# A change to a kernel

A Trainium2 kernel in raw Bass. Each change is traced through the code before it is run; then its result is given, and at the end why.

## The inputs

From the reference program:

~~~python
kernel_name = 'mk_sandwich_d1_jaxref_r4_909d2b'
~~~

The reference program's inputs, by name, type and shape:

~~~text
L0_attn_x: float32 [8, 512, 256]
L0_attn_Wqkv: float32 [768, 256]
L0_attn_bqkv: float32 [768]
L0_attn_Wout: float32 [256, 256]
L0_attn_bout: float32 [256]
L0_attn_Wimp: float32 [1, 256]
L0_attn_bimp: float32 [1]
L0_attn_Walpha: float32 [16, 256]
L0_attn_balpha: float32 [16]
L0_attn_spike_threshold: float32 []
L0_attn_log_k: float32 [16]
L0_attn_qk_scale: float32 []
L0_ffn_Wr: float32 [8, 256]
L0_ffn_W1: float32 [8, 256, 1024]
L0_ffn_b1: float32 [8, 1024]
L0_ffn_Wo: float32 [1024, 256]
L0_ffn_bo: float32 [256]
L0_ffn_gamma: float32 [256]
L0_ffn_beta: float32 [256]
~~~

## The kernel

This version passes the check below. Parts that the changes do not touch are left out, as marked.

~~~python
import numpy as np
import concourse.bass as bass
from concourse import mybir
from contextlib import ExitStack
F32 = mybir.dt.float32
BF16 = mybir.dt.bfloat16
I32 = mybir.dt.int32
U32 = mybir.dt.uint32
ALU = mybir.AluOpType
ACT = mybir.ActivationFunctionType
AXX = mybir.AxisListType.X
P = 128
B, T, C = 8, 512, 256
H, D = 16, 16
E, FF = 8, 1024
NT = T // P
CC = C // P
FC = FF // P
TOK = B * T
TILES = TOK // P
HG = 4
G = H // HG
QKV = 3 * C
COLS = QKV + H + 1
NQK = 2 * H
SLOTS = TOK // P + E - 1
BG = 5
NB = 2 * BG
TURNS = -(-SLOTS // NB)
BLOCKS = TURNS * NB
CAPB = TOK // P + 1
ROW = 2 * C + 1
# ... lines 33 to 45 left out
    link(nc.vector.scalar_tensor_tensor(out=t, in0=v, scalar=-0.5, in1=out, op0=ALU.mult, op1=ALU.mult))
    link(nc.vector.tensor_tensor(t, t, out, ALU.mult))
    link(nc.vector.scalar_tensor_tensor(out=out, in0=t, scalar=1.5, in1=out, op0=ALU.add, op1=ALU.mult))
def inverse_sqrt(nc, link, out, v, t):
    inverse_sqrt_guess(nc, link, out, v, t)
    for _ in range(3):
# ... lines 52 to 63 left out
def sandwich_kernel(nc, x, w_all, b_all, wout_t, bout, thr, log_k, qk_scale, wr_t, w1, b1, wo, bo, gamma, beta, out):
    ctx = ExitStack()
    with ctx:
        def sb(name, shape, dt=F32):
            return ctx.enter_context(nc.sbuf_tensor(name, shape, dt))
        s_sent = ctx.enter_context(nc.semaphore("rows_sent"))
        s_pad = ctx.enter_context(nc.semaphore("empty_rows_sent"))
        s_out = ctx.enter_context(nc.semaphore("rows_out"))
        cleared = []
        def sem(name):
            s = ctx.enter_context(nc.semaphore(name))
            cleared.append(s.num)
            return s
        def clear_all():
            assert cleared == list(range(cleared[0], cleared[0] + len(cleared)))
            nc.all_engine_barrier(sems_to_clear=range(cleared[0], cleared[-1] + 1))
        def bc(ap, shape):
            return ap.broadcast_to(shape)
        PSH = ctx.enter_context(nc.psum_tensor("banks", [P, 8 * 512], F32))
        bank = [PSH[:, 512 * i:512 * (i + 1)] for i in range(8)]
        MB, EB, PTB = (0, 1), (2, 3), (4, 5)
        BA, BB = 6, 7
# ... lines 86 to 91 left out
        ball = sb("ball", [P, COLS])
# ... lines 93 to 103 left out
        iota_k = sb("iota_k", [P, BLOCKS])
        iota_cap = sb("iota_cap", [P, E])
        iota_p = sb("iota_p", [P, 1])
        pid_i = sb("pid_i", [P, 1], I32)
        cap_i = sb("cap_i", [P, E], I32)
        fill = sb("fill", [P, ROW])
        base = sb("base", [P, E])
        idcol = sb("idcol", [P, NT], I32)
        xs_d = nc.dram_tensor("xs_scratch", ((E * CAPB + 1) * P, ROW), F32, kind="Internal").ap()
        s_w = sem("weights_loaded")
# ... lines 114 to 116 left out
        s_dve = sem("dve_chain")
        s_pool = sem("pool_chain")
        s_x = sem("x_loaded")
# ... lines 120 to 124 left out
        s_qkv = sem("qkv_biased")
# ... lines 126 to 160 left out
        s_h = sem("h_normalised")
        s_hT = sem("h_transposed")
        s_hTc = sem("hT_copied")
        s_lg = sem("router_logits_ready")
        s_oh = sem("onehot_ready")
# ... lines 166 to 171 stand in the diff
        s_up = sem("expert_up_ready")
# ... lines 173 to 185 stand in the diff
        x_sb = ab("x_sb", [P, NT, C])
        xnT = ab("xnT", [P, CC, T])
        xnT2 = ab("xnT2", [P, CC, T])
        st6 = ab("st6", [P, NT, 6])
        mv = ab("mv", [P, NT, 2])
# ... lines 191 to 193 left out
        qkv = ab("qkv", [P, NT, COLS])
# ... lines 195 to 223 left out
        mx8 = ab("mx8", [P, NT, 8])
        ix8 = ab("ix8", [P, NT, 8], U32)
        exf = ab("exf", [P, NT])
        onehot = ab("onehot", [P, NT, E])
# ... lines 228 to 237 stand in the diff
                    sp.dma_start(wrT[:, c, :], wr_t[c * P:(c + 1) * P, :]).then_inc(s_w, 16)
                sp.dma_start(ball[:, :], b_all.partition_broadcast(P)).then_inc(s_w, 16)
                sp.dma_start(boutB[:, :], bout.partition_broadcast(P)).then_inc(s_w, 16)
                sp.dma_start(thrB[:, :], thr.partition_broadcast(P)).then_inc(s_w, 16)
                sp.dma_start(logk[:, :], log_k.partition_broadcast(P)).then_inc(s_w, 16)
                sp.dma_start(qks[:, :], qk_scale.partition_broadcast(P)).then_inc(s_w, 16)
                sp.wait_ge(s_fillset, 1)
                sp.dma_start(xs_d[E * CAPB * P:(E * CAPB + 1) * P, :], fill[:, :]).then_inc(s_fill, 16)
                sp.wait_ge(s_w, NW)
                sp.wait_ge(s_fill, 16)
            @block.gpsimd
            def _(pool):
                n = [0]
                def link(ins):
                    n[0] += 1
                    ins.then_inc(s_pool, 1)
                    pool.wait_ge(s_pool, n[0])
                nc.gpsimd.memset(fill[:, 0:2 * C], 0.0)
                nc.gpsimd.memset(fill[:, 2 * C:ROW].bitcast(I32), TOK).then_inc(s_fillset, 1)
# ... lines 257 to 260 left out
                nc.gpsimd.affine_select(out=ident[:, :], in_=ident[:, :], compare_op=ALU.not_equal, fill=1.0,
                                        base=0, pattern=[[-1, P]], channel_multiplier=1)
                nc.gpsimd.affine_select(out=ident_bf[:, :], in_=ident_bf[:, :], compare_op=ALU.not_equal, fill=1.0,
                                        base=0, pattern=[[-1, P]], channel_multiplier=1)
                nc.gpsimd.affine_select(out=mask_bf[:, :], in_=mask_bf[:, :], compare_op=ALU.is_ge, fill=MASKED,
                                        base=0, pattern=[[-1, P]], channel_multiplier=1)
                nc.gpsimd.affine_select(out=lower[:, :], in_=ones[:, :], compare_op=ALU.is_gt, fill=0.0,
                                        base=0, pattern=[[1, P]], channel_multiplier=-1)
# ... lines 269 to 278 left out
            def _(act):
                nc.scalar.preload_act_table_set("natural_log_exp_and_others")
                act.wait_ge(s_w, NW)
                nc.scalar.activation(safe[:, :], qks[:, :], ACT.Exp, scale=-1.0).then_inc(s_act, 1)
                act.wait_ge(s_dve, 2)
                nc.scalar.activation(lk2[:, :], gcoef[:, :], ACT.Exp, scale=-1.0).then_inc(s_act, 1)
                act.wait_ge(s_act, 2)
                nc.scalar.activation(gcoef[:, :], lk2[:, :], ACT.Ln, bias=1.0).then_inc(s_act, 1)
            @block.vector
            def _(dve):
                n = [0]
                def link(ins):
                    n[0] += 1
                    ins.then_inc(s_dve, 1)
                    dve.wait_ge(s_dve, n[0])
                for t in (*tokE, *tokM):
                    nc.vector.memset(t[:, :, :, :], 0.0)
                for i in range(2):
                    nc.vector.memset(Qz[i][:, :, :], 0.0)
                for i in range(G):
                    last = nc.vector.memset(vaug[i][:, :, :, :], 0.0)
                link(last)
                for i in range(G):
                    nc.vector.memset(vaug[i][:, :, :, D:D + 1], 1.0)
                dve.wait_ge(s_w, NW)
                link(nc.vector.scalar_tensor_tensor(out=gcoef[:, :], in0=logk[:, :], scalar=-1.0, in1=logk[:, :],
                                                    op0=ALU.mult, op1=ALU.max))
                dve.wait_ge(s_act, 1)
                link(nc.vector.tensor_scalar(safe[:, :], safe[:, :], 1.0, None, ALU.add))
                link(nc.vector.reciprocal(safe[:, :], safe[:, :]))
                link(nc.vector.tensor_scalar(safe[:, :], safe[:, :], 1.5, None, ALU.mult))
                dve.wait_ge(s_act, 3)
                link(nc.vector.scalar_tensor_tensor(out=lk2[:, :], in0=logk[:, :], scalar=0.0, in1=gcoef[:, :],
                                                    op0=ALU.max, op1=ALU.add))
                link(nc.vector.tensor_scalar(lk2[:, :], lk2[:, :], 1e-6, None, ALU.add))
# ... lines 314 to 323 stand in the diff
        E_LAG = 4
        F_LAG = 4
        S_LAG = 5
        P_LAG = 6
        X_LAG = 7
        K_LAG = 8
        PREP_AT = {6: 1, 15: 2, 25: 3, 36: G}
        BUILD_AT = {0: 1, 3: 2, 7: 3, 33: G}
# ... lines 332 to 337 stand in the diff
            def done(u, lag):
                if u < 0 and not prev:
                    return 0
                return max(u + lag + 1, 0) if prev else u + 1
            def finished(g):
                return g + 1 + (1 if prev else 0)
            def unit_of(k):
                g, unit = UNITS[k % NU]
                return g, unit
# ... lines 347 to 353 stand in the diff
                @block.vector
                def _(dve):
                    n = [0]
                    def link(ins):
                        n[0] += 1
                        ins.then_inc(s_dve, 1)
                        dve.wait_ge(s_dve, n[0])
                    def row_stats(rows_of):
# ... lines 362 to 367 left out
                        nc.vector.tensor_scalar(vare[:, :], mv[:, :, 1], 1e-5, None, ALU.add).then_inc(s_var, 1)
# ... lines 369 to 371 left out
                    def normalise(dst_of, rows_of, signal):
                        for j in range(NT):
                            last = nc.vector.tensor_scalar(dst_of(j), rows_of(j), mv[:, j, 0:1], rstd[:, j:j + 1],
                                                           ALU.subtract, ALU.mult)
                        last.then_inc(signal, 1)
                    def distance(u):
                        if done(u, T_LAG) > 0:
                            dve.wait_ge(s_t, done(u, T_LAG))
                        nc.vector.scalar_tensor_tensor(out=cR[u % RC][:, :], in0=yR[u % RY][:, :], scalar=YMIN,
                                                       in1=cR[u % RC][:, :], op0=ALU.max, op1=ALU.mult).then_inc(s_f, 1)
# ... lines 382 to 391 left out
                    def keep_probsT(u):
# ... lines 393 to 397 left out
                        src = bank[PTB[u % 2]]
# ... lines 399 to 408 left out
                    def heads(g):
                        dve.wait_ge(s_ovT, finished(g))
                        if g == 0 and tail:
                            dve.wait_ge(s_yT, CC)
# ... lines 413 to 417 left out
                        dst = ytok[:, :, c:c + HG * D].rearrange("p t (h d) -> p t h d", h=HG)
                        nc.vector.tensor_tensor(dst, v[:, :, :, 0:D], bc(rs[:, :, :].unsqueeze(3), [P, NT, HG, D]),
                                                ALU.mult).then_inc(s_ytok, 1)
# ... lines 421 to 423 left out
                    def tail_bias():
                        dve.wait_ge(s_o, NT)
                        nc.vector.tensor_tensor(ob[:, :, :], PSH[:, 512 * BA:512 * (BA + 2)].rearrange(
                            "p (t c) -> p t c", t=NT), bc(boutB[:, :].unsqueeze(1), [P, NT, C]),
                            ALU.add).then_inc(s_or, 1)
# ... lines 429 to 454 left out
                    def tail_slots():
# ... lines 456 to 461 left out
                        link(nc.vector.tensor_tensor(base[:, :], run[:, NT - 1, :], tot[:, NT - 1, :], ALU.add))
                        link(nc.vector.tensor_tensor(run[:, :, :], run[:, :, :], rank, ALU.add))
                        link(nc.vector.tensor_tensor(run[:, :, :], run[:, :, :], onehot[:, :, :], ALU.mult))
                        link(nc.vector.reduce_sum(posf[:, :], run[:, :, :], AXX))
                        nc.vector.tensor_copy(pos[:, :], posf[:, :]).then_inc(s_pos, 1)
                        dve.wait_ge(s_id, 1)
# ... lines 468 to 474 stand in the diff
                        normalise(x_of, x_of, s_xn)
                    def head_bias(j):
                        dve.wait_ge(s_proj, j + 1)
# ... lines 478 to 485 stand in the diff
                        link(nc.vector.reciprocal(ez[:, :, :], ez[:, :, :]))
                        if units:
                            dve.wait_ge(s_ga, 1)
                        nc.vector.tensor_scalar(spike_next[:, :], ez[:, :, H], thrB[:, 0:1], None, ALU.is_gt)
                        nc.vector.tensor_tensor(ga_next[:, :, :], ez[:, :, 0:H],
                                                bc(gcoef[:, :].unsqueeze(1), [P, NT, H]), ALU.mult)
# ... lines 492 to 517 left out
                    def head_times():
                        link(nc.vector.tensor_tensor(t2, r, r, ALU.mult))
                        nc.vector.tensor_copy(ratio[:, :, 0:H], r[:, :, 0:H])
                        nc.vector.tensor_scalar(ratio[:, :, H:NQK], r[:, :, H:NQK], -1.0, None,
                                                ALU.mult).then_inc(s_ratio, 1)
                        link(nc.vector.tensor_tensor(t2, t2, sp2, ALU.mult))
                        nc.vector.tensor_scalar(t2, t2, 1.0, None, ALU.add).then_inc(s_tsq, 1)
                    def head_times2():
                        dve.wait_ge(s_tguess, 1)
                        inverse_sqrt_step(nc, link, i2, t2, z)
                        nc.vector.tensor_tensor(time_[:, :, :], t2, i2, ALU.mult).then_inc(s_stats, 1)
# ... lines 529 to 582 left out
                def _(act):
                    def copy_operands_qe(g):
# ... lines 585 to 593 left out
                        nc.scalar.copy(KE[i][:, :], bank[BB]).then_inc(s_evac, 1)
                    def copy_operands_m(g):
                        act.wait_ge(s_tokT, 3 * preps.index(g) + 3)
                        nc.scalar.copy(KM[g % 2][:, :], bank[BA]).then_inc(s_evac, 1)
# ... lines 598 to 620 left out
                    def copy_pv(g):
# ... lines 622 to 624 left out
                        nc.scalar.copy(ov[:, :], bank[BB]).then_inc(s_ov, 1)
                    def copy_transposed(dst, ready, done_):
                        for c in range(CC):
                            act.wait_ge(ready, c + 1)
                            nc.scalar.copy(dst[:, c, :], bank[BA + c]).then_inc(done_, 1)
                    n = [0]
                    def guess_inverse_sqrt(out, v, signal):
# ... lines 632 to 634 left out
                        nc.scalar.activation(out, out, ACT.Exp, scale=-0.5).then_inc(signal, 1)
# ... lines 636 to 680 left out
                def _(pool):
# ... lines 682 to 686 left out
                    def build_q(g):
                        hq = slice(g % G * HG, (g % G + 1) * HG)
                        q, dst = part(0, g), tokQ[g % 2]
# ... lines 690 to 697 left out
                    def build_k(g):
# ... lines 699 to 701 left out
                        nc.gpsimd.tensor_tensor(tokM[g % 2][:, :, :, D + 1:2 * D], kk[:, :, :, 1:D],
                                                bc(ratio[:, :, hk].unsqueeze(3), S1), ALU.mult).then_inc(s_tok, 1)
                    def build_v(g):
# ... lines 705 to 714 left out
                        nc.gpsimd.tensor_copy(vaug[g % G][:, :, :, 0:D], part(2 * C, g)).then_inc(s_v, 1)
                    def difference(u):
                        if done(u, W_LAG) > 0:
                            pool.wait_ge(s_b, done(u, W_LAG))
                        nc.gpsimd.tensor_tensor(cR[u % RC][:, :], yR[u % RY][:, :], cR[u % RC][:, :],
                                                ALU.subtract).then_inc(s_d, 1)
# ... lines 721 to 729 left out
                    for k in range(NU):
                        if units and k == T_LAG:
# ... lines 732 to 734 left out
                            nc.gpsimd.tensor_scalar(gaF[:, :, :], ga_next[:, :, :], FC0, 0.0, ALU.mult,
                                                    ALU.add).then_inc(s_ga, 1)
# ... lines 737 to 741 left out
                        if tail and k == 3:
                            nc.gpsimd.tensor_copy(xrow[:, :, 2 * C].bitcast(I32), idcol[:, :]).then_inc(s_id, 1)
                        if tail and k == 17:
                            pool.wait_ge(s_on, 1)
                            pool.wait_ge(s_xr, 16)
                            nc.gpsimd.tensor_tensor(xrow[:, :, 0:C], xrow[:, :, 0:C], ob[:, :, :],
                                                    ALU.add).then_inc(s_x1, 1)
                        if tail and k == 36:
                            pool.wait_ge(s_pos, 1)
                            pool.wait_ge(s_h, 1)
                            pool.wait_ge(s_id, 1)
                            for j in range(NT):
                                pool.indirect_dma_start(
                                    out=xs_d, out_offset=bass.IndirectOffsetOnAxis(ap=pos[:, j:j + 1], axis=0),
                                    in_=xrow[:, j, :], in_offset=None).then_inc(s_sent, 16)
# ... lines 757 to 763 left out
                def _(pe):
# ... lines 765 to 769 left out
                    def transpose_operands_qe(g):
# ... lines 771 to 774 left out
                        if g == 1 and head:
                            pe.wait_ge(s_xnT, CC)
                        if g == 2 and tail:
                            pe.wait_ge(s_or, 1)
                        if g in (3, G) and head:
                            pe.wait_ge(s_qkv, NT)
                        if g >= 3 and units:
                            pe.wait_ge(s_ytok, finished(g - 3))
                        if g == G and tail:
                            pe.wait_ge(s_pos, 1)
# ... lines 785 to 800 left out
                    def dots(u):
# ... lines 802 to 804 left out
                        for h, t, off, w in unit:
                            dst = bank[EB[u % 2]]
# ... lines 807 to 836 left out
                    def transpose_values(g):
# ... lines 838 to 840 left out
                        if g == 2 and tail:
                            pe.wait_ge(s_pos, 1)
# ... lines 843 to 846 left out
                    def transpose_rows(rows_of, signal):
                        for c in range(CC):
# ... lines 849 to 851 left out
                            last.then_inc(signal, 1)
                    def project_out():
                        pe.wait_ge(s_yTc, CC)
# ... lines 855 to 860 left out
                    def route():
                        pe.wait_ge(s_hTc, CC)
# ... lines 863 to 867 left out
                    def rank():
                        pe.wait_ge(s_oh, 1)
                        oh = onehot[:, :, :].rearrange("p i e -> p (i e)")
                        nc.tensor.matmul(bank[BA][:, 64:64 + NT * E], lower[:, :], oh, start=True, stop=True)
                        nc.tensor.matmul(bank[BA][:, 128:128 + NT * E], ones[:, :], oh, start=True,
                                         stop=True).then_inc(s_rank, 1)
                    def project(j):
# ... lines 875 to 883 stand in the diff
                        last.then_inc(s_proj, 1)
                    for k in range(NU):
                        if units:
                            lorentz(k)
# ... lines 888 to 926 left out
        turn(0, units=True, head=True, tail=False)
# ... lines 928 to 930 left out
        turn(B, units=False, head=False, tail=True)
        actx.close()
        woS = sb("woS", [P, FC, C])
        boB = sb("boB", [P, C])
        gaB = sb("gaB", [P, C])
        beB = sb("beB", [P, C])
        block_row = sb("block_row", [P, BLOCKS], I32)
        block_expert = sb("block_expert", [P, BLOCKS], I32)
        cnt = sb("cnt", [P, E])
        cnt_i = sb("cnt_i", [P, E], I32)
        nblk = sb("nblk", [P, E])
        ends = [sb(f"ends{i}", [P, E]) for i in range(2)]
        cmp = sb("cmp", [P, BLOCKS, E])
        ebf = sb("ebf", [P, BLOCKS])
# ... lines 945 to 999 stand in the diff
        out_v = out.rearrange("b t c -> (b t) c")
        hrow = [sb(f"hrow{i}", [P, C]) for i in range(RW)]
        xrows = [sb(f"xrows{i}", [P, C]) for i in range(NB)]
        xids = [sb(f"xids{i}", [P, 1]) for i in range(NB)]
        hb = [sb(f"hb{i}", [P, C]) for i in range(RW)]
        w1S = [sb(f"w1S{i}", [P, CC, FF]) for i in range(RW)]
# ... lines 1006 to 1008 left out
        acc = [sb(f"acc{i}", [P, BG, C]) for i in range(2)]
        res = [sb(f"res{i}", [P, BG, C]) for i in range(2)]
        ids = [sb(f"ids{i}", [P, BG], I32) for i in range(2)]
        e6 = sb("e6", [P, BG, 6])
        emv = sb("emv", [P, BG, 2])
        ers = sb("ers", [P, BG])
        eva = sb("eva", [P, BG])
        etm = sb("etm", [P, BG])
# ... lines 1017 to 1027 stand in the diff
                return max(u + lag + 1, 0) if prev else u + 1
            def group_at(k, after):
                for g in range(2):
                    at = NORM_AT[g] + after
                    if at == k and units or at == k + NB and prev:
                        return g
                return None
            def groups_done(g, after, here):
                at = NORM_AT[g] + after
                if at < NB <= NORM_AT[g] + here:
                    return 0
                steps = [NORM_AT[x] + after for x in range(2)]
                return sum(1 for x in steps if x % NB <= at % NB and (prev if x >= NB else units))
            with nc.Block() as block:
                @block.sync
                def _(sp):
                    def load_weights(u):
                        i = u % RW
                        if done(u - RW, UP_LAG) > 0:
                            sp.wait_ge(s_up, done(u - RW, UP_LAG))
                            sp.wait_ge(s_gelu, 2 * done(u - RW, UP_LAG))
                        e = sp.value_load(block_expert[0:1, bass.ds(it * NB + u, 1)], min_val=0, max_val=E - 1)
                        sp.dma_start(w1S[i][:, :, :], w1_v[bass.ds(e, 1)].rearrange("o p c f -> p (o c) f")
                                     ).then_inc(s_w1[i], 16)
                        with nc.allow_non_contiguous_dma("an expert's bias, a column per chunk"):
                            sp.dma_start(b1S[i][:, :], b1_v[bass.ds(e, 1)].rearrange("o p f -> p (o f)")
                                         ).then_inc(s_w1[i], 16)
                    def load_rows(u):
                        i = u % RW
                        if done(u - RW, ROWS_LAG) > 0:
                            sp.wait_ge(s_ehT, done(u - RW, ROWS_LAG))
                            sp.wait_ge(s_hb, done(u - RW, ROWS_LAG))
                        at = sp.value_load(block_row[0:1, bass.ds(it * NB + u, 1)], min_val=0, max_val=E * CAPB)
                        sp.dma_start(hrow[i][:, :], xs_v[bass.ds(at, 1), :, C:2 * C].rearrange("o p c -> p (o c)")
# ... lines 1062 to 1068 stand in the diff
                                     ).then_inc(s_rows[i], 16)
# ... lines 1070 to 1085 stand in the diff
                    n = [0]
                    def link(ins):
# ... lines 1088 to 1094 stand in the diff
                        for j in range(BG):
                            last = nc.vector.bn_aggr(emv[:, j, :], e6[:, j, :])
                        link(last)
                        link(nc.vector.tensor_scalar(eva[:, :], emv[:, :, 1], eps, None, ALU.add))
                        inverse_sqrt(nc, link, ers[:, :], eva[:, :], etm[:, :])
# ... lines 1100 to 1130 stand in the diff
                        act.wait_ge(s_ehT, done(u, ROWS_LAG))
                        if done(u - 2, UP_LAG) > 0:
                            act.wait_ge(s_up, done(u - 2, UP_LAG))
                        nc.scalar.copy(hnT[u % 2][:, :, :],
                                       bank[6 + u % 2][:, 0:CC * P].rearrange("p (c q) -> p c q", c=CC)
                                       ).then_inc(s_ehTc, 1)
                    def gelu(u):
                        i = u % RW
                        act.wait_ge(s_up, done(u, UP_LAG))
                        if u >= 0:
                            act.wait_ge(s_w1[i], 32 * (u // RW + 1))
                        if done(u - 2, DOWN_LAG) > 0:
                            act.wait_ge(s_down, done(u - 2, DOWN_LAG))
                        for half in range(2):
                            for f in range(half * FC // 2, (half + 1) * FC // 2):
                                at = 1024 * (u % 2) + P * f
                                last = nc.scalar.activation(hid[u % 2][:, f, :], PSH[:, at:at + P], ACT.Gelu,
                                                            bias=b1S[i][:, f:f + 1])
                            last.then_inc(s_gelu, 1)
                    for k in range(NB):
                        if now(k, ROWS_LAG):
                            copy_hT(k - ROWS_LAG)
                        if now(k, UP_LAG):
                            gelu(k - UP_LAG)
                @block.tensor
                def _(pe):
                    def turn_rows(u):
                        if u >= 0:
                            pe.wait_ge(s_hrow[u % RW], 16 * (u // RW + 1))
                        if done(u - 2, ROWS_LAG) > 0:
                            pe.wait_ge(s_ehTc, done(u - 2, ROWS_LAG))
# ... lines 1162 to 1165 left out
                    def up(u):
                        i = u % RW
                        if done(u, ROWS_LAG) > 0:
                            pe.wait_ge(s_ehTc, done(u, ROWS_LAG))
# ... lines 1170 to 1179 left out
                    def down(u):
                        if done(u - 2, DOWN_LAG) > 0:
                            pe.wait_ge(s_sum, done(u - 2, DOWN_LAG))
                        if done(u, UP_LAG) > 0:
                            pe.wait_ge(s_gelu, 2 * done(u, UP_LAG))
                        for f in range(FC):
# ... lines 1186 to 1191 stand in the diff
                        if now(k, ROWS_LAG):
                            turn_rows(k - ROWS_LAG)
                        if now(k, DOWN_LAG):
# ... lines 1195 to 1205 stand in the diff
                        if done(u - RW, DOWN_LAG) > 0:
# ... lines 1207 to 1244 stand in the diff
            expert_turn(it, units=True, prev=True)
        expert_turn(TURNS, units=False, prev=True)
def kernel(**inputs):
    import numpy as _np
    import concourse.bacc as _bacc
# ... lines 1250 to 1281 left out
~~~

## The check

Each version is built for the chip and then run in the instruction-level simulator with its race detector on. The run must end, and the outputs must be finite and agree with the reference within bounds. A version can fail by a data race, a semaphore race, a deadlock, NaN or inf, wrong values, a read of memory that it has not written, or a refusal by the build. The simulator fills memory that was never written with NaN and refuses most reads of bytes that still belong to an earlier tile.

## Change 1, to the kernel above

~~~diff
--- before.py
+++ after.py
@@ -166,6 +166,7 @@
         s_rank = sem("ranks_ready")
         s_pos = sem("slots_ready")
         s_id = sem("numbers_ready")
+        s_tab = sem("block_table_ready")
         s_hb = sem("expert_h_biased")
         s_ehT = sem("expert_h_transposed")
         s_ehTc = sem("expert_hT_copied")
@@ -173,13 +174,14 @@
         s_gelu = sem("gelu_ready")
         s_down = sem("expert_down_ready")
         s_sum = sem("down_read")
-        s_n1 = sem("first_norm_ready")
-        s_gb = sem("gamma_beta_ready")
-        s_n2 = sem("second_norm_ready")
         s_res = sem("expert_rows_ready")
         s_hrow = [sem(f"expert_h_loaded_{i}") for i in range(RW)]
         s_rows = [sem(f"rows_loaded_{i}") for i in range(NB)]
         s_w1 = [sem(f"expert_loaded_{i}") for i in range(RW)]
+        x_v = x.rearrange("b (t p) c -> b p t c", p=P)
+        def batch_of(b):
+            one = x_v[b:b + 1] if isinstance(b, int) else x_v[bass.ds(b, 1)]
+            return one.rearrange("o p t c -> p (o t) c")
         actx = ExitStack()
         def ab(name, shape, dt=F32):
             return actx.enter_context(nc.sbuf_tensor(name, shape, dt))
@@ -228,10 +230,11 @@
         run = ab("run", [P, NT, E])
         posf = ab("posf", [P, NT])
         pos = ab("pos", [P, NT], I32)
-        NW = 16 * (3 * CC + 5)
+        NW = 16 * (3 * CC + 6)
         with nc.Block() as block:
             @block.sync
             def _(sp):
+                sp.dma_start(x_sb[:, :, :], batch_of(0)).then_inc(s_w, 16)
                 for c in range(CC):
                     sp.dma_start(wall[:, c, :], w_all[c * P:(c + 1) * P, :]).then_inc(s_w, 16)
                     sp.dma_start(woutT[:, c, :], wout_t[c * P:(c + 1) * P, :]).then_inc(s_w, 16)
@@ -314,10 +317,6 @@
                 link(nc.vector.reciprocal(lk2[:, :], lk2[:, :]))
                 link(nc.vector.tensor_scalar(gcoef[:, :], lk2[:, :], -FSCALE, None, ALU.mult))
         clear_all()
-        x_v = x.rearrange("b (t p) c -> b p t c", p=P)
-        def batch_of(b):
-            one = x_v[b:b + 1] if isinstance(b, int) else x_v[bass.ds(b, 1)]
-            return one.rearrange("o p t c -> p (o t) c")
         W_LAG = 1
         D_LAG = 2
         T_LAG = 3
@@ -332,6 +331,7 @@
         def turn(b, units, head, tail):
             preps = (list(range(1, G)) if units else []) + ([G] if head else [])
             prev = tail
+            proj_bank = [BA if units else 2 * ((j + NT - 1) % NT) for j in range(NT)]
             HEAD_NORM, TAIL_NORM, TAIL_NORM2 = 1, 1 + head, 2 + head
             def now(k, lag):
                 return units if k >= lag else prev
@@ -347,7 +347,7 @@
             with nc.Block() as block:
                 @block.sync
                 def _(sp):
-                    if head:
+                    if head and units:
                         sp.dma_start(x_sb[:, :, :], batch_of(b + 1)).then_inc(s_x, 16)
                     if tail:
                         sp.dma_start(xrow[:, :, 0:C], batch_of(b - 1)).then_inc(s_xr, 16)
@@ -468,7 +468,8 @@
                         nc.vector.tensor_scalar(idcol[:, :], idcol[:, :], float(T), None, ALU.add)
                     x_of = lambda j: x_sb[:, j, :]
                     def head_stats():
-                        dve.wait_ge(s_x, 16)
+                        if units:
+                            dve.wait_ge(s_x, 16)
                         row_stats(x_of)
                     def head_norm():
                         row_scale(HEAD_NORM)
@@ -478,8 +479,8 @@
                         if units and j == 0:
                             dve.wait_ge(s_tok, 6 * (G - 1))
                             dve.wait_ge(s_v, G - 1)
-                        nc.vector.tensor_tensor(qkv[:, j, :], PSH[:, 512 * BA:512 * BA + COLS], ball[:, :],
-                                                ALU.add).then_inc(s_qkv, 1)
+                        nc.vector.tensor_tensor(qkv[:, j, :], PSH[:, 512 * proj_bank[j]:512 * proj_bank[j] + COLS],
+                                                ball[:, :], ALU.add).then_inc(s_qkv, 1)
                     def head_gates():
                         dve.wait_ge(s_ez, 1)
                         link(nc.vector.tensor_scalar(ez[:, :, :], ez[:, :, :], 1.0, None, ALU.add))
@@ -875,9 +876,9 @@
                         pe.wait_ge(s_xnT, CC)
                         if j == 0 and units:
                             pe.wait_ge(s_ytok, finished(0))
-                        if j >= 1:
+                        if j >= 1 and units:
                             pe.wait_ge(s_qkv, j)
-                        for dst, c0, c1 in ((BA, 0, 512), (BB, 512, COLS)):
+                        for dst, c0, c1 in ((proj_bank[j], 0, 512), (proj_bank[j] + 1, 512, COLS)):
                             for c in range(CC):
                                 last = nc.tensor.matmul(bank[dst][:, 0:c1 - c0], xnT[:, c, j * P:(j + 1) * P],
                                                         wall[:, c, c0:c1], start=(c == 0), stop=(c == CC - 1))
@@ -945,55 +946,6 @@
         stf = sb("stf", [P, BLOCKS])
         pad_f = sb("pad_f", [P, E])
         pad_i = sb("pad_i", [P, E], I32)
-        with nc.Block() as block:
-            @block.sync
-            def _(sp):
-                sp.dma_start(woS[:, :, :], wo.rearrange("(f p) c -> p f c", p=P)).then_inc(s_w, 16)
-                for dst, src in ((boB, bo), (gaB, gamma), (beB, beta)):
-                    sp.dma_start(dst[:, :], src.partition_broadcast(P)).then_inc(s_w, 16)
-                sp.wait_ge(s_w, 64)
-            @block.vector
-            def _(dve):
-                n = [0]
-                def link(ins):
-                    n[0] += 1
-                    ins.then_inc(s_dve, 1)
-                    dve.wait_ge(s_dve, n[0])
-                link(nc.vector.tensor_scalar(pad_f[:, :], base[:, :], iota_p[:, 0:1], None, ALU.add))
-                nc.vector.tensor_copy(pad_i[:, :], pad_f[:, :]).then_inc(s_pos, 1)
-                link(nc.vector.scalar_tensor_tensor(out=cnt[:, :], in0=base[:, :], scalar=float(P - 1),
-                                                    in1=iota_cap[:, :], op0=ALU.add, op1=ALU.subtract))
-                link(nc.vector.tensor_copy(cnt_i[:, :], cnt[:, :]))
-                link(nc.vector.tensor_scalar(cnt_i[:, :], cnt_i[:, :], 7, None, ALU.logical_shift_right))
-                link(nc.vector.tensor_copy(nblk[:, :], cnt_i[:, :]))
-                link(nc.vector.tensor_copy(ends[0][:, :], nblk[:, :]))
-                a, z, s = 0, 1, 1
-                while s < E:
-                    nc.vector.tensor_copy(ends[z][:, 0:s], ends[a][:, 0:s])
-                    link(nc.vector.tensor_tensor(ends[z][:, s:E], ends[a][:, s:E], ends[a][:, 0:E - s], ALU.add))
-                    a, z, s = z, a, 2 * s
-                link(nc.vector.tensor_tensor(cmp[:, :, :], bc(ends[a][:, :].unsqueeze(1), [P, BLOCKS, E]),
-                                             bc(iota_k[:, :].unsqueeze(2), [P, BLOCKS, E]), ALU.is_le))
-                link(nc.vector.reduce_sum(ebf[:, :], cmp[:, :, :], AXX))
-                link(nc.vector.tensor_tensor(cmp[:, :, :], cmp[:, :, :],
-                                             bc(nblk[:, :].unsqueeze(1), [P, BLOCKS, E]), ALU.mult))
-                link(nc.vector.reduce_sum(stf[:, :], cmp[:, :, :], AXX))
-                link(nc.vector.tensor_tensor(stf[:, :], iota_k[:, :], stf[:, :], ALU.subtract))
-                link(nc.vector.scalar_tensor_tensor(out=stf[:, :], in0=ebf[:, :], scalar=float(E), in1=stf[:, :],
-                                                    op0=ALU.is_lt, op1=ALU.mult))
-                link(nc.vector.scalar_tensor_tensor(out=stf[:, :], in0=ebf[:, :], scalar=float(CAPB), in1=stf[:, :],
-                                                    op0=ALU.mult, op1=ALU.add))
-                nc.vector.tensor_copy(block_row[:, :], stf[:, :])
-                link(nc.vector.tensor_scalar(ebf[:, :], ebf[:, :], float(E - 1), None, ALU.min))
-                link(nc.vector.tensor_copy(block_expert[:, :], ebf[:, :]))
-            @block.gpsimd
-            def _(pool):
-                pool.wait_ge(s_pos, 1)
-                for e in range(E):
-                    pool.indirect_dma_start(out=xs_d, out_offset=bass.IndirectOffsetOnAxis(ap=pad_i[:, e:e + 1], axis=0),
-                                            in_=fill[:, :], in_offset=None).then_inc(s_pad, 16)
-                pool.wait_ge(s_pad, 16 * E)
-        clear_all()
         w1_v = w1.rearrange("e (c p) f -> e p c f", p=P)
         b1_v = b1.rearrange("e (f p) -> e p f", p=P)
         xs_v = xs_d.rearrange("(k p) c -> k p c", p=P)
@@ -1017,11 +969,12 @@
         ROWS_LAG = 2
         UP_LAG = 3
         DOWN_LAG = 4
-        RES_LAG = BG
+        RES_LAG = 3
         NORM_AT = (BG - 1 + DOWN_LAG, NB - 1 + DOWN_LAG)
         def expert_turn(it, units, prev):
+            spare = 0 if units else BLOCKS - SLOTS
             def now(k, lag):
-                return units if k >= lag else prev
+                return units if k >= lag else prev and k - lag < -spare
             def done(u, lag):
                 if u < 0 and not prev:
                     return 0
@@ -1062,7 +1015,7 @@
                                      ).then_inc(s_hrow[i], 16)
                     def load_residual(u):
                         i = u % NB
-                        if u >= 0 and prev:
+                        if u >= BG and prev:
                             sp.wait_ge(s_res, 1)
                         at = sp.value_load(block_row[0:1, bass.ds(it * NB + u, 1)], min_val=0, max_val=E * CAPB)
                         sp.dma_start(xrows[i][:, :], xs_v[bass.ds(at, 1), :, 0:C].rearrange("o p c -> p (o c)")
@@ -1070,16 +1023,24 @@
                         with nc.allow_non_contiguous_dma("a number per row"):
                             sp.dma_start(xids[i][:, :], xs_v[bass.ds(at, 1), :, 2 * C:ROW].rearrange("o p c -> p (o c)")
                                          ).then_inc(s_rows[i], 16)
+                    if not prev:
+                        sp.dma_start(woS[:, :, :], wo.rearrange("(f p) c -> p f c", p=P)).then_inc(s_w, 16)
+                        for dst, src in ((boB, bo), (gaB, gamma), (beB, beta)):
+                            sp.dma_start(dst[:, :], src.partition_broadcast(P)).then_inc(s_w, 16)
+                        sp.wait_ge(s_tab, 1)
                     for k in range(NB):
                         if units:
+                            load_weights(k)
+                            if not prev and k == 0:
+                                sp.wait_ge(s_pad, 16 * E)
                             load_rows(k)
-                            load_weights(k)
                         if now(k, RES_LAG):
                             load_residual(k - RES_LAG)
                     if units:
                         for i in range(RW):
                             sp.wait_ge(s_hrow[i], 16 * (NB // RW))
                             sp.wait_ge(s_w1[i], 32 * (NB // RW))
+                        for i in range(NB - RES_LAG):
                             sp.wait_ge(s_rows[i], 32)
                 @block.vector
                 def _(dve):
@@ -1088,7 +1049,35 @@
                         n[0] += 1
                         ins.then_inc(s_dve, 1)
                         dve.wait_ge(s_dve, n[0])
-                    def normalise(a, eps, signal):
+                    def block_table():
+                        link(nc.vector.tensor_scalar(pad_f[:, :], base[:, :], iota_p[:, 0:1], None, ALU.add))
+                        nc.vector.tensor_copy(pad_i[:, :], pad_f[:, :]).then_inc(s_pos, 1)
+                        link(nc.vector.scalar_tensor_tensor(out=cnt[:, :], in0=base[:, :], scalar=float(P - 1),
+                                                            in1=iota_cap[:, :], op0=ALU.add, op1=ALU.subtract))
+                        link(nc.vector.tensor_copy(cnt_i[:, :], cnt[:, :]))
+                        link(nc.vector.tensor_scalar(cnt_i[:, :], cnt_i[:, :], 7, None, ALU.logical_shift_right))
+                        link(nc.vector.tensor_copy(nblk[:, :], cnt_i[:, :]))
+                        link(nc.vector.tensor_copy(ends[0][:, :], nblk[:, :]))
+                        a, z, s = 0, 1, 1
+                        while s < E:
+                            nc.vector.tensor_copy(ends[z][:, 0:s], ends[a][:, 0:s])
+                            link(nc.vector.tensor_tensor(ends[z][:, s:E], ends[a][:, s:E], ends[a][:, 0:E - s], ALU.add))
+                            a, z, s = z, a, 2 * s
+                        link(nc.vector.tensor_tensor(cmp[:, :, :], bc(ends[a][:, :].unsqueeze(1), [P, BLOCKS, E]),
+                                                     bc(iota_k[:, :].unsqueeze(2), [P, BLOCKS, E]), ALU.is_le))
+                        link(nc.vector.reduce_sum(ebf[:, :], cmp[:, :, :], AXX))
+                        link(nc.vector.tensor_tensor(cmp[:, :, :], cmp[:, :, :],
+                                                     bc(nblk[:, :].unsqueeze(1), [P, BLOCKS, E]), ALU.mult))
+                        link(nc.vector.reduce_sum(stf[:, :], cmp[:, :, :], AXX))
+                        link(nc.vector.tensor_tensor(stf[:, :], iota_k[:, :], stf[:, :], ALU.subtract))
+                        link(nc.vector.scalar_tensor_tensor(out=stf[:, :], in0=ebf[:, :], scalar=float(E), in1=stf[:, :],
+                                                            op0=ALU.is_lt, op1=ALU.mult))
+                        link(nc.vector.scalar_tensor_tensor(out=stf[:, :], in0=ebf[:, :], scalar=float(CAPB), in1=stf[:, :],
+                                                            op0=ALU.mult, op1=ALU.add))
+                        nc.vector.tensor_copy(block_row[:, :], stf[:, :])
+                        link(nc.vector.tensor_scalar(ebf[:, :], ebf[:, :], float(E - 1), None, ALU.min))
+                        nc.vector.tensor_copy(block_expert[:, :], ebf[:, :]).then_inc(s_tab, 1)
+                    def normalise(a, eps):
                         for j in range(BG):
                             last = nc.vector.bn_stats(e6[:, j, :], a[:, j, :])
                         link(last)
@@ -1100,31 +1089,44 @@
                         for j in range(BG):
                             last = nc.vector.tensor_scalar(a[:, j, :], a[:, j, :], emv[:, j, 0:1], ers[:, j:j + 1],
                                                            ALU.subtract, ALU.mult)
-                        last.then_inc(signal, 1)
+                        link(last)
                     def add_down(u):
                         g, j = u % NB // BG, u % BG
                         dve.wait_ge(s_down, done(u, DOWN_LAG))
                         if done(u, ROWS_LAG) > 0:
                             dve.wait_ge(s_hb, done(u, ROWS_LAG))
-                        if u >= 0 and j == 0 and prev:
-                            dve.wait_ge(s_res, g + 1)
+                        if u >= 0 and j == 0 and g == 1 and prev:
+                            dve.wait_ge(s_res, 1)
                         nc.vector.tensor_tensor(acc[g][:, j, :], bank[4 + u % 2][:, 0:C], hb[u % RW][:, :],
                                                 ALU.add).then_inc(s_sum, 1)
                     def first_norm(g):
-                        u = (g + 1) * BG - 1
-                        dve.wait_ge(s_sum, done(u if NORM_AT[g] < NB else u - NB, DOWN_LAG))
-                        normalise(acc[g], 1e-12, s_n1)
+                        u = (g + 1) * BG - 1 if NORM_AT[g] < NB else -1 - spare
+                        dve.wait_ge(s_sum, done(u, DOWN_LAG))
+                        a = acc[g][:, :, :]
+                        normalise(acc[g], 1e-12)
+                        link(nc.vector.tensor_tensor(a, a, bc(gaB[:, :].unsqueeze(1), [P, BG, C]), ALU.mult))
+                        link(nc.vector.tensor_tensor(a, a, bc(beB[:, :].unsqueeze(1), [P, BG, C]), ALU.add))
                     def second_norm(g):
-                        if groups_done(g, 2, 3) > 0:
-                            dve.wait_ge(s_gb, groups_done(g, 2, 3))
-                        normalise(acc[g], 1e-5, s_n2)
+                        normalise(acc[g], 1e-5)
+                        blocks = range(BG - (spare if g == 1 else 0))
+                        for j in blocks:
+                            i = g * BG + j
+                            if g == 0 or i - NB + RES_LAG >= 0:
+                                dve.wait_ge(s_rows[i], 32)
+                            nc.vector.tensor_tensor(res[g][:, j, :], acc[g][:, j, :], xrows[i][:, :], ALU.add)
+                        for j in blocks:
+                            last = nc.vector.tensor_copy(ids[g][:, j:j + 1], xids[g * BG + j][:, :].bitcast(I32))
+                        last.then_inc(s_res, 1)
+                    if not prev:
+                        block_table()
+                        dve.wait_ge(s_w, 64)
                     for k in range(NB):
                         if now(k, DOWN_LAG):
                             add_down(k - DOWN_LAG)
                         if group_at(k, 0) is not None:
                             first_norm(group_at(k, 0))
-                        if group_at(k, 3) is not None:
-                            second_norm(group_at(k, 3))
+                        if group_at(k, 1) is not None:
+                            second_norm(group_at(k, 1))
                 @block.scalar
                 def _(act):
                     def copy_hT(u):
@@ -1186,6 +1188,8 @@
                             last = nc.tensor.matmul(bank[4 + u % 2][:, 0:C], hid[u % 2][:, f, :], woS[:, f, :],
                                                     start=(f == 0), stop=(f == FC - 1))
                         last.then_inc(s_down, 1)
+                    if not prev:
+                        pe.wait_ge(s_w, 64)
                     for k in range(NB):
                         if now(k, UP_LAG):
                             up(k - UP_LAG)
@@ -1195,11 +1199,6 @@
                             down(k - DOWN_LAG)
                 @block.gpsimd
                 def _(pool):
-                    n = [0]
-                    def link(ins):
-                        n[0] += 1
-                        ins.then_inc(s_pool, 1)
-                        pool.wait_ge(s_pool, n[0])
                     def add_bias(u):
                         if u >= 0:
                             pool.wait_ge(s_hrow[u % RW], 16 * (u // RW + 1))
@@ -1207,38 +1206,28 @@
                             pool.wait_ge(s_sum, done(u - RW, DOWN_LAG))
                         nc.gpsimd.tensor_tensor(hb[u % RW][:, :], hrow[u % RW][:, :], boB[:, :],
                                                 ALU.add).then_inc(s_hb, 1)
-                    def gamma_beta(g):
-                        a = acc[g][:, :, :]
-                        if groups_done(g, 0, 2) > 0:
-                            pool.wait_ge(s_n1, groups_done(g, 0, 2))
-                        link(nc.gpsimd.tensor_tensor(a, a, bc(gaB[:, :].unsqueeze(1), [P, BG, C]), ALU.mult))
-                        nc.gpsimd.tensor_tensor(a, a, bc(beB[:, :].unsqueeze(1), [P, BG, C]), ALU.add).then_inc(s_gb, 1)
                     def send(g):
-                        if groups_done(g, 3, 4) > 0:
-                            pool.wait_ge(s_n2, groups_done(g, 3, 4))
-                        for i in range(g * BG, (g + 1) * BG):
-                            if NORM_AT[g] - NB + 4 >= RES_LAG:
-                                pool.wait_ge(s_rows[i], 32)
-                        for j in range(BG):
-                            nc.gpsimd.tensor_tensor(res[g][:, j, :], acc[g][:, j, :], xrows[g * BG + j][:, :], ALU.add)
-                        for j in range(BG):
-                            last = nc.gpsimd.tensor_copy(ids[g][:, j:j + 1], xids[g * BG + j][:, :].bitcast(I32))
-                        last.then_inc(s_res, 1)
-                        pool.wait_ge(s_res, groups_done(g, 4, 4))
-                        for j in range(BG):
+                        if groups_done(g, 1, 2) > 0:
+                            pool.wait_ge(s_res, groups_done(g, 1, 2))
+                        for j in range(BG - (spare if g == 1 else 0)):
                             pool.indirect_dma_start(
                                 out=out_v, out_offset=bass.IndirectOffsetOnAxis(ap=ids[g][:, j:j + 1], axis=0),
                                 in_=res[g][:, j, :], in_offset=None, bounds_check=TOK - 1,
                                 oob_is_err=False).then_inc(s_out, 16)
+                    if not prev:
+                        pool.wait_ge(s_pos, 1)
+                        for e in range(E):
+                            pool.indirect_dma_start(
+                                out=xs_d, out_offset=bass.IndirectOffsetOnAxis(ap=pad_i[:, e:e + 1], axis=0),
+                                in_=fill[:, :], in_offset=None).then_inc(s_pad, 16)
+                        pool.wait_ge(s_w, 64)
                     for k in range(NB):
-                        if group_at(k, 4) is not None:
-                            send(group_at(k, 4))
+                        if group_at(k, 2) is not None:
+                            send(group_at(k, 2))
                         if now(k, ROWS_LAG):
                             add_bias(k - ROWS_LAG)
-                        if group_at(k, 2) is not None:
-                            gamma_beta(group_at(k, 2))
                     if prev:
-                        pool.wait_ge(s_out, it * (16 * NB))
+                        pool.wait_ge(s_out, it * (16 * NB) - 16 * spare)
             clear_all()
         expert_turn(0, units=True, prev=False)
         with nc.Fori(1, TURNS) as it:
~~~

### Trace

1. The diff in order.
- New semaphore `s_tab`; `s_n1`, `s_gb`, `s_n2` dropped; `x_v`/`batch_of` moved up.
- `NW` gains 16, and batch 0's `x_sb` load joins the setup.
- `proj_bank` spreads the projections of a turn without units over PSUM banks; the `s_x` load and wait and the `s_qkv` wait then apply only with `units`.
- The table/padding block moves into `expert_turn(0)`: `woS`, `boB`, `gaB`, `beB`, `pad_i`, `block_row`, `block_expert`, with `s_w`, `s_pos`, `s_pad`, `s_tab`.
- `RES_LAG` goes 5 to 3; `spare` skips block 39; `load_residual` waits from `u >= BG`.
- Gamma/beta and the `res`/`ids` writes go from GpSimd to VectorE; the second norm is at +1 and the send at +2.

2. Setup. Three loads per `c` with CC=2 make 6, then `ball`, `boutB`, `thrB`, `logk`, `qks` make 5, plus `x_sb` makes 12. `NW = 16 * (3*2 + 6)` = 192, so the counts agree. `batch_of` is defined before its use, and `x_sb` is complete at `sp.wait_ge(s_w, NW)`, before the barrier in `clear_all()`.

3. Projection banks without units. j=0 gives 2*3=6, j=1 gives 0, j=2 gives 2, j=3 gives 4. The pairs are 6/7, 0/1, 2/3 and 4/5, all disjoint. COLS = 768+17 = 785 fits in 1024 columns. Does PE collide with the reader? VectorE reads pair j after `s_proj >= j+1`, while PE writes another pair. Banks 6/7 also hold the transposes; `pe.wait_ge(s_xnT, CC)` precedes the first write. With units all j use BA and `s_qkv` still gates. The rest of the prologue is left out.

4. Table block inside turn 0. VectorE writes `pad_f` (linked), then `pad_i` with `s_pos`; Pool waits `s_pos >= 1` and scatters eight times. SP waits `s_tab >= 1` before `value_load`. `block_row` is written before `block_expert`, whose copy carries `s_tab`, on a strict FIFO engine with a linked instruction between. `load_rows(0)` comes after `sp.wait_ge(s_pad, 16 * E)` = 128, so no row read passes the padding. Weights and biases: 4 loads give 64, awaited by VectorE, PE and Pool. That also orders the increments before the clear.

5. Residual loads. Turn 0: `load_residual(0..6)` at k=3..9. Turn 1: u=-3,-2,-1 fill slots 7, 8, 9 at k=0..2, then u=0..6. SP awaits slots 0..6 at the end. `second_norm(1)` at k=4 awaits slots with i-10+3 >= 0, that is 7, 8, 9; slots 5 and 6 were awaited by SP in the turn before. Overwriting slot 5 at k=8 follows `s_res >= 1`, signalled at VectorE's k=4. Slots 0..4 had their reader at k=9 of the last turn, behind the barrier. Inputs are ordered.

6. Could SP's `s_res` wait at k=8 cycle? It needs VectorE through k=4, whose `add_down(0)` needs down(0), up(0) and the first loads, all issued by SP earlier. It needs `s_rows[7..9]` from SP k=0..2. There is no path back to k=8.

7. Last turn, `spare` = 40-39 = 1. For DOWN_LAG 4 the units are -4, -3, -2, since -1 < -1 is false. `first_norm(1)` uses u=-2, `done(-2,4)` = 3, matching three additions. Row 4 of `acc[1]` holds finite old data and is not sent. Four residual slots, 5..8, are read; 7 and 8 come at k=0,1. `s_out` expects 640-16 = 624 = 39*16, and the sends total 39. The counts agree.

8. Norm schedule: NORM_AT = (8, 13). Group 0: first norm k=8, second k=9, send at step 10, which is k=0 of the next turn. Group 1: first k=3, second k=4, send k=5, all in the next turn. `groups_done(0,1,2)`: 9 < 10 <= 10 returns 0, so the send relies on the barrier. `groups_done(1,1,2)`: steps 9 and 14, with 14%10=4, count 1; Pool waits `s_res >= 1`, the increment of k=4. The reads of `res` after their writes are covered.

9. Does the write of `res` after its earlier send have cover? Turn 1, group 0:
- Pool k=0: `indirect_dma_start(... ap=ids[0][:, j:j+1] ... in_=res[0][:, j, :])` five times, each with `then_inc(s_out, 16)`.
- VectorE k=9 of the same turn: `nc.vector.tensor_tensor(res[g][:, j, :], acc[g][:, j, :], xrows[i][:, :], ALU.add)` with g=0, then the `ids[0]` copies.
The only shown wait on `s_out` is Pool's `pool.wait_ge(s_out, it * (16 * NB) - 16 * spare)`, after Pool's whole loop. VectorE's waits in turn 1 are `s_down`, `s_hb`, `s_sum`, `s_res`, `s_rows` and its own link; none depends on `s_out`.

10. Is there an indirect order? `s_hb` comes from Pool's `add_bias`, issued after the sends, but that proves only that the DMAs were issued. The Trainium skill's DMA page says a DMA's data is known complete only at its full semaphore count, and that descriptor completion is separate from the issuing queue. SP's loads and PE's matmuls wait on nothing from `s_out`. The barrier after the turn comes later than k=9. So the DMA reads of `res[0]` and the VectorE overwrite lie in one turn without an edge.

11. Was this covered before the change? Group 0's addition was at 8+4=12, k=2 of the next turn, just before its own send; the next rewrite was a turn later, past the `s_out` wait. The move of the write to k=9 puts it in the turn whose k=0 holds the old send. The wait stayed in place while the write crossed to the other side of it.

12. Group 1: written at k=4, sent at k=5, next written in the following turn after the end wait. That one holds. Turn 0 has no earlier send, so the first conflict is in `Fori` trip it=1, repeated in trips 2 and 3.

13. Other moved accesses. `acc[1]` is rewritten by `add_down(5)` at k=9 after `s_res >= 1`; `acc[0]` is rewritten in the next turn. Each norm stage on `acc` is linked. The new VectorE operands are fp32 in SBUF, or an int32 bitcast copy, and legal.

14. Weighing: counts, banks, table and padding hold. The unordered pair on `res[0]` and `ids[0]` exists on every schedule as a missing edge, although in time the sends would usually be finished long before k=9, so values would probably be right. A race detector that follows semaphores should report a data race in the first looped expert turn.

Verdict before the run: it fails with a data race (chance of passing: 13 in 100).

### Result

The version failed with a data race.

~~~text
RaceCondition: Single-core race (core 0)
WRITE(res0) without proper synchronization with prior op READ(res0) that updates rows_out to 16, but this WRITE only waited on rows_out >= 0. The prior op is SDMA packets on SWDGE queue 0 (qPoolDynamic) engines 0,1,2,3,4,5,6,7,8,9,10,11,12,13,14,15 (#40 on engine 0).
Prior Instruction I-9271 :  PL DMACopy out=[dt.float32@out_x_set:[[256, 4096], [1, 256]]] in=[dt.float32@res0_set:[[1280, 128], [1, 256]], dt.int32@ids0_set:[[5, 128], [1, 1]], R[Pool_val_4095_9269]] queue=qPoolDynamic mode=Copy oob_is_err=False cce_op=AluOpType.bypass single_packet=False ant_dge_precooked=False  update:S[rows_out]+=16
Current Instruction I-8797 : DVE TensorTensor wait:S[rows_loaded_0]>=32 out=[dt.float32@res0_set:[[1280, 128], [1, 256]]] in=[dt.float32@acc0_set:[[1280, 128], [1, 256]], dt.float32@xrows0_set:[[256, 128], [1, 256]]] op=AluOpType.add 
~~~

## Trying a fix

Steps 9 to 11 found this race. `I-9271` is Pool's `send(0)` reading `res0`, with `rows_out` (`s_out`) rising by 16; `I-8797` is VectorE's addition in `second_norm(0)`, waiting on `rows_loaded_0` only. The same order is missing for `ids0`. A full `s_out` count must precede both overwrites.

~~~diff
--- before.py
+++ after.py
@@ -1225,8 +1225,8 @@
                         if group_at(k, 2) is not None:
                             send(group_at(k, 2))
+                        if prev and k == BG + ROWS_LAG:
+                            pool.wait_ge(s_out, it * (16 * NB) - 16 * spare)
                         if now(k, ROWS_LAG):
                             add_bias(k - ROWS_LAG)
-                    if prev:
-                        pool.wait_ge(s_out, it * (16 * NB) - 16 * spare)
             clear_all()
         expert_turn(0, units=True, prev=False)
~~~

Pool now waits at k=7, after both sends and before `add_bias(5)`. VectorE's `add_down(5)` at k=9 waits for `s_hb` 8, which that bias raises, so the writes of `res[0]` and `ids[0]` follow all sends. The total stays 160 per turn and 624 at the end. `send(1)` needs only VectorE's k=4, so no cycle appears. The risks are a fault hidden behind the first one and a detector that does not carry the order through `s_hb`; the barrier already needs such carrying. Chance of passing: 86 in 100.

The patched version passed the check.

The run confirms the cause and that the order through `s_hb` is followed; the patched version was not run on a chip. It cures the race: Pool reaches `add_bias(5)` only after `s_out` is complete, and VectorE waits for that bias. It gives up the overlap of Pool's biases from k=7 on with sends still in flight, including `send(1)`, which `res[0]` does not need. The one wait also covers `ids[0]`, whose race no message reports.

## Why change 1 failed

The deciding rule is the Trainium skill's, on its DMA page: only the full completion count shows that a DMA has finished, so a compute engine may rewrite the DMA's source buffer only when ordered after it. Before the change, the end-of-turn `s_out` wait and `clear_all()` supplied this. The order is missing on a chip as well. Nearly a whole turn separates the accesses, so wrong values may seldom or never show; that is inferred, as the version was not run on a chip.

The trace in hindsight. Steps 9 to 11 decided it. Step 10 rightly held that `s_hb` alone proved only issue; the patched version makes it proof of completion by placing the wait before `add_bias(5)`. The message confirms the `res[0]` half; the `ids[0]` half is not named. The banks in step 3 and the counts in step 7 stand in the patched version, which keeps those lines and that `s_out` count. Group 1 in step 12 holds there too, although the wait now stands at k=7, still after the send at k=5 and before the next turn's write. Step 3 rested partly on a left-out prologue.

To carry over. When a write to a DMA source buffer moves to another engine or an earlier pipeline step, recheck that the completion wait for the previous DMA from that buffer still lies before the write, across turn boundaries.
